# A change to a kernel

A Trainium2 kernel in raw Bass for eight cores. Each change is traced through the code before it is run; then its result is given, and at the end why.

## The inputs

From the reference program:

~~~python
kernel_name = 'mk_conv_preact_d2_conv_nchw512_e6a6fe'
~~~

The reference program's inputs, by name, type and shape, before any split over the cores:

~~~text
x: float32 [16, 512, 64, 64]
L0_conv_K_w: float32 [49, 512]
L0_conv_K_b: float32 [49]
L0_conv_conv0_w: float32 [512, 512]
L0_conv_conv0_b: float32 [512]
L0_conv_ln_w: float32 [512, 7, 7]
L0_conv_ln_b: float32 [512, 7, 7]
L0_conv_conv1_w: float32 [512, 512]
L0_conv_conv1_b: float32 [512]
L1_conv_WA: float32 [128, 512]
L1_conv_bA: float32 [128]
L1_conv_WB: float32 [128, 512]
L1_conv_bB: float32 [128]
L1_conv_WV: float32 [128, 512]
L1_conv_bV: float32 [128]
L1_conv_WR: float32 [512, 128]
L1_conv_bR: float32 [512]
~~~

## The kernel

This version passes the check below. Parts that the changes do not touch are left out, as marked.

~~~python
from contextlib import ExitStack
import concourse.bass as bass
from concourse import mybir
F32 = mybir.dt.float32
F16 = mybir.dt.float16
ALU = mybir.AluOpType
ACT = mybir.ActivationFunctionType
AX = mybir.AxisListType
P = 128
CORES = 8
BATCH_ALL, C, H, W = 16, 512, 64, 64
B = BATCH_ALL // CORES
HW = H * W
CT = C // P
K = 7
KK = K * K
SV, SH = 8, 4
PHASES = SV * SH
AV, AH = H // SV, W // SH
PIX = AV * AH
PHASED = PHASES * 2 * PIX
CHUNK = 512
CHUNKS = HW // CHUNK
GC = P // PHASES
PACK = CHUNK // PIX
PC = GC * PACK
PACKS = C // PC
PPT = P // PC
PAIR = 2
PAIRS = PACKS // PAIR
NT = HW // P
EB, FB = 2, 3
SROW = 12
ROWS = EB * SV
RROW = 2 * ROWS * SROW
# ... lines 36 to 43 left out
ADDS = SH
GROUP = C // 32
MID = C // 4
QKV = 3 * MID
EPS = 1e-5
K_SCALE = 256.0
W_SCALE = 32.0
F_SCALE = 8.0
X_RING, R_RING, T_RING, Y_RING, B_RING = 3, 3, 2, 2, 4
OUTS = CT * CHUNKS
O_RING, O_LEAD = 8, 5
XS_SIZE = 4096
LAST_OUT = 2
RAW_SLOTS = 6
NR = 4
LAG = 4
AHEAD = 3
ADD_AT, MEASURE_AT = 5, 6
POOL_ADDS = 2
MEAN_AT, VAR_AT = 2 * PPT - 1, 2 * PPT + 2
Y_HALF = PPT // 2
Y_FIRST, Y_SECOND = PPT - 2, PPT + 1
HIGHS_AT = {2 * PPT + 3 + m: (m,) for m in range(CHUNKS)} | {
# ... lines 67 to 78 stand in the diff
        return before + (t + 1 if i == 0 else 1)
    return before + (CT if i == 0 else 1) + t + 1
def tile_at(k, position):
    t, n = divmod(k - position, PPT)
    return t if n == 0 and t >= 0 else None
def qkv_bank(nt):
    return EARLY_BANK if nt == NR else nt % NR
# ... lines 86 to 91 left out
class Chain:
    def __init__(self, eng, sem):
        self.eng, self.sem, self.n = eng, sem, 0
    def after(self, ins):
        self.step(ins)
        self.eng.wait_ge(self.sem, self.n)
    def step(self, ins):
        self.n += 1
        ins.then_inc(self.sem, 1)
def conv_attention_program(nc, x, KwT, Kb, c0T, c0b, lnw, lnb, c1T, c1b, w1T, b1, WRT, bR, out):
    with ExitStack() as ctx:
        def sb(name, shape, dt):
            return ctx.enter_context(nc.sbuf_tensor(name, shape, dt))
        def sem(name):
            return ctx.enter_context(nc.semaphore(name))
        X = sb("X", [P, CT, HW], F32)
        N = sb("N", [P, CT * NROW], F16)
        YN = sb("YN", [P, HW], F32)
        CW = YN[:, :].bitcast(F16).rearrange("p (l h t o) -> p l h t o", l=2, h=2, t=CT)
        CWD = nc.dram_tensor("conv_weights", [P, 2 * HW], F16)
        V = YN[:, :]
        W1 = N[:, CT * PHASED:CT * PHASED + 2 * CT * QKV]
        W1h, W1l = (W1[:, k * CT * QKV:(k + 1) * CT * QKV].rearrange("p (t o) -> p t o", t=CT) for k in range(2))
        WR = N[:, CT * PHASED + 2 * CT * QKV:CT * PHASED + 2 * CT * QKV + 2 * C].bitcast(F32)
        assert CT * PHASED + 2 * CT * QKV + 2 * C <= CT * NROW
        S_AT, S_RING = PHASED, 2
        T1_AT = S_AT + S_RING * SREC
        assert T1_AT + PACK * TOEP <= (CT - 1) * PHASED
        W1f = N[:, (CT - 1) * PHASED:(CT - 1) * PHASED + 2 * CT * QKV].bitcast(F32).rearrange("p (t k) -> p t k", t=CT)
        XS = sb("XS", [P, XS_SIZE], F16)
        XT = XS[:, 0:NR * 2 * C].rearrange("p (r n) -> p r n", r=NR)
        GT = XS[:, 0:2 * C].bitcast(F32)
        GD = XS[:, 2 * C:2 * C + 2 * MID].bitcast(F32)
        RAW = sb("RAW", [P, (R_RING - 1) * PAIR * PACK * RROW], F16)
        ARENA = PACK * TOEP + PAIR * PACK * RROW
        TW = sb("TW", [P, ARENA], F16)
        YS = sb("YS", [P, Y_RING, CHUNK], F32)
        CWf = RAW[:, 0:2 * CT * C].bitcast(F32).rearrange("p (t o) -> p t o", t=CT)
        raw = RAW[:, :]
# ... lines 131 to 136 stand in the diff
        FRD = nc.dram_tensor("filters", [C, SREC], F16)
        ND = nc.dram_tensor("normalized", [C, NROW], F16)
        YD = nc.dram_tensor("convolved", [C, HW], F32)
        X1D = nc.dram_tensor("layer0", [C, HW], F32)
        layer0 = X1D.ap().rearrange("(t p) n -> p t n", p=P)
# ... lines 142 to 144 left out
        EX = arena[:, 2 * NT * KK:4 * NT * KK].rearrange("p (n h k) -> p n h k", h=2, k=KK)
        TB = arena[:, 0:NR * 2 * QKV].bitcast(F32).rearrange("p (r n) -> p r n", r=NR)
        AE = arena[:, NR * 2 * QKV:NR * 4 * QKV].bitcast(F32).rearrange("p (r n) -> p r n", r=NR)
        tail = max(4 * NT * KK, NR * 4 * QKV)
        assert tail + 4 * CHUNK <= ARENA and Y_RING == 2 and NR == 4
        XN = [YS[:, 0, :], YS[:, 1, :],
              arena[:, tail:tail + 2 * CHUNK].bitcast(F32), arena[:, tail + 2 * CHUNK:tail + 4 * CHUNK].bitcast(F32)]
        XN1 = [N[:, CT * PHASED - (r + 1) * 2 * CHUNK:CT * PHASED - r * 2 * CHUNK].bitcast(F32) for r in range(NR)]
        xs_used = X_RING * PACK * XROW
        assert xs_used + 2 * CT * KK <= XS_SIZE
        FH, FL = (XS[:, k:k + CT * KK].rearrange("p (t k) -> p t k", t=CT) for k in (xs_used, xs_used + CT * KK))
        KTh, KTl = sb("KTh", [P, CT, KK], F16), sb("KTl", [P, CT, KK], F16)
# ... lines 157 to 162 stand in the diff
        GM = sb("GM", [P, P], F32)
        ONE = sb("ONE", [P, P], F32)
        GSEL, QM, SCM = sb("GSEL", [P, P], F32), sb("QM", [P, P // GC], F32), sb("SCM", [P, C // GC], F32)
        F0, F1 = sb("F0", [P, CT, KK], F32), sb("F1", [P, CT, KK], F32)
        ST = sb("ST", [P, CT, 8, 6], F32)
        MV = sb("MV", [P, CT, 2], F32)
        NS = sb("NS", [P, 6, CT], F32)
        NRM = sb("NRM", [P, 2, CT], F32)
        MX4 = F1
        MX, MC, DG = sb("MX", [P, KK], F32), sb("MC", [P, 1], F32), sb("DG", [P, KK], F32)
        SE, RD = sb("SE", [P, KK], F32), sb("RD", [P, KK], F32)
        SCR = F0[:, :, :].rearrange("p t k -> p (t k)")[:, 0:C // GC]
        SC, RSC = sb("SC", [P, CT], F32), sb("RSC", [P, CT], F32)
        MC4 = RSC[:, :]
        NM, SS, RR = (sb(n, [P, NR, 2], F32) for n in ("NM", "SS", "RR"))
        bank = [ctx.enter_context(nc.psum_tensor(f"bank{k}", [P, 512], F32)) for k in range(8)]
        half = [b[:, :].bitcast(F16) for b in bank]
# ... lines 180 to 184 left out
        x1_in = [sem(f"x1_in{s}") for s in range(O_RING)]
        out_stored = [sem(f"out_stored{s}") for s in range(O_RING)]
# ... lines 187 to 195 left out
        xn_ready, hi_ready, lo_ready = sem("xn_ready"), sem("hi_ready"), sem("lo_ready")
# ... lines 197 to 212 left out
        raw_first, raw_in = sem("raw_first"), [sem(f"raw_in{k}") for k in range(R_RING)]
# ... lines 214 to 217 left out
        toep_ready = sem("toep_ready")
        pack_done = sem("pack_done")
        ys_ready = sem("ys_ready")
        y_out = [sem(f"y_out{k}") for k in range(Y_RING)]
        y_in = sem("y_in")
# ... lines 223 to 228 stand in the diff
        block = ctx.enter_context(nc.Block())
        def apart(eng):
            eng.sem_inc(turnstile, 1)
        def rows(t, k):
            return bass.AP(X, t * HW + (k + SV // 2) % SV * W, [[CT * HW, P], [SV * W, AV], [1, W]])
        def by_column(v):
            return v.rearrange("p (n v) -> p v n", v=SH)
        def plane(layer, t, q, lo):
            if layer == 0:
                return (t * PHASES + q) * XROW + lo * XPART + (AH if q < PHASES // 2 else 0)
            return t * PHASED + (q * 2 + lo) * PIX
        def phased(layer, t, k, lo):
            return bass.AP(N, plane(layer, t, k * SH, lo),
# ... lines 242 to 251 left out
        def pixels(layer, t, nt, lo):
            return bass.AP(N, plane(layer, t, nt, lo), [[CT * NROW, P], [1, PIX]])
# ... lines 254 to 267 left out
        def y_in_place(p0, p1, g):
            return bass.AP(YN, (p0 * PC + g) * HW, [[GC * HW, (p1 - p0) * PACK], [HW // SV, SV], [1, HW // SV]])
        def y_landed(i, t):
            return (i * (2 * CT + 1) + 2 * t + 2 + (t == CT - 1)) * GC * 16
        def y_stored(t, p0, p1, g):
            return bass.AP(YD, (t * P + p0 * PC) * HW + g * SH * PIX,
                           [[P * PIX, (p1 - p0) * PACK], [GC * SH * PIX, SV], [1, SH * PIX]])
        def uses(ring, k, of=PACKS):
# ... lines 276 to 278 left out
        def _(sp):
# ... lines 280 to 285 left out
            def fetch(i, k):
                t, j = divmod(k, CHUNKS)
                sp.wait_ge(out_stored[k % O_RING], (i * (OUTS // O_RING) + k // O_RING + 1) * 16)
                sp.dma_start(STG[k % O_RING], layer0[:, t, j * CHUNK:(j + 1) * CHUNK]
                             ).then_inc(x1_in[k % O_RING], 16)
            for r in range(O_RING):
                sp.sem_inc(out_stored[r], 16)
# ... lines 293 to 300 left out
            def image(i, more):
# ... lines 302 to 317 left out
                if i == 0:
# ... lines 319 to 322 left out
                    sp.dma_start(CWD.ap(), YN[:, :].bitcast(F16)).then_inc(cw_stored, 16)
                else:
                    sp.wait_ge(o_done, (i + 1) * OUTS)
                    sp.dma_start(YN[:, :].bitcast(F16), CWD.ap()).then_inc(cw_in, 16)
# ... lines 327 to 330 left out
                def fetch_x(k):
                    if k >= X_RING:
                        sp.wait_ge(pack_done, i * PACKS + k - X_RING + 1)
# ... lines 334 to 336 left out
                def fetch_filters(n):
                    if n >= R_RING:
                        sp.wait_ge(toep_ready, (i * PACKS + (n - R_RING + 1) * PAIR) * GC)
                    for g in range(GC):
                        for h in range(2):
                            if n == 0:
                                sp.dma_start(filters_in_slot(1, 1, g, h), filters_stored(1, 1, g)).then_inc(raw_in[0], 16)
                            else:
                                sp.dma_start(filters_in_slot(n * PAIR, PAIR, g, h), filters_stored(n * PAIR, PAIR, g)
                                             ).then_inc(raw_in[n % R_RING], 16)
# ... lines 347 to 353 left out
                store_filters(0, 0, PAIR * PC, fr_first_stored)
                store_filters(0, PAIR * PC, P, fr_stored[0])
                sp.wait_ge(raw_zeroed, (i + 1) * 2)
                apart(sp)
                sp.wait_ge(fr_first_stored, (i + 1) * 16)
                for g in range(GC // 2):
                    for h in range(2):
                        sp.dma_start(filters_in_slot(0, 1, g, h), filters_stored(0, 1, g)).then_inc(raw_first, 16)
                for k in range(PACKS):
                    if k in FR_STORE_AT:
                        store_filters(FR_STORE_AT.index(k) + 1, 0, P, fr_stored[FR_STORE_AT.index(k) + 1])
                    ahead = k + PAIR
                    if k == 0:
                        fetch_filters(0)
                        sp.wait_ge(fr_stored[0], (i + 1) * 16)
                        apart(sp)
                    if k % PAIR == 0 and ahead < PACKS:
                        if ahead % PPT == 0:
                            sp.wait_ge(fr_stored[ahead // PPT], (i + 1) * 16)
                            apart(sp)
                        fetch_filters(ahead // PAIR)
                    if k >= X_RING:
                        fetch_x(k)
                    if k == PPT + 7:
# ... lines 378 to 401 stand in the diff
                        dst = out[i, t * P:(t + 1) * P, j * CHUNK:(j + 1) * CHUNK]
                        sp.dma_start(dst, STG[k % O_RING]).then_inc(out_stored[k % O_RING], 16)
                        if O_RING <= k + O_LEAD < OUTS:
                            fetch(i, k + O_LEAD)
                else:
                    for k in range(0, OUTS, LAST_OUT):
                        t, j = divmod(k, CHUNKS)
                        sp.wait_ge(o_added, (i + 1) * OUTS + k + LAST_OUT)
                        at = slice(j * CHUNK, (j + LAST_OUT) * CHUNK)
# ... lines 411 to 414 left out
            for r in range(O_RING):
                sp.wait_ge(out_stored[r], ((B - 1) * (OUTS // O_RING) + 1) * 16)
            sp.wait_ge(last_stored, OUTS // LAST_OUT * 16)
        @block.gpsimd
        def _(pool):
            n = 0
            def put(ins):
                nonlocal n
                n += 1
                ins.then_inc(pool_const, 1)
                pool.wait_ge(pool_const, n)
            put(pool.memset(ID[:, :], 0.0))
            put(pool.affine_select(out=ID[:, :], in_=ID[:, :], compare_op=ALU.not_equal, fill=1.0, base=0,
                                   pattern=[[-1, P]], channel_multiplier=1))
            put(pool.tensor_copy(IDh[:, :], ID[:, :]))
            put(pool.memset(ONE[:, :], 1.0))
            for m, size, wide, value in ((GM, GROUP, GROUP, 1.0 / GROUP),):
                v = m[:, :].rearrange("p (a b) -> p a b", b=wide)
                put(pool.memset(m[:, :], value))
                put(pool.affine_select(out=v, in_=v, compare_op=ALU.is_ge, fill=0.0, base=0,
                                       pattern=[[-size, P // size], [0, wide]], channel_multiplier=1))
# ... lines 436 to 441 stand in the diff
                if ph == 0:
                    pool.wait_ge(norm_ready, scales(i, 1, t))
                    apart(pool)
                if m >= NR and m != (CT - 1) * CHUNKS:
                    pool.wait_ge(lo_ready, i * 32 + m - NR + 1)
                    apart(pool)
                pool.tensor_scalar(slot(m), piece(t, ph), NRM[:, 0, t:t + 1], NRM[:, 1, t:t + 1],
                                   ALU.mult, ALU.add).then_inc(xn_ready, 1)
            def normalize0(i, k):
                ph, t = tile_of(i, k)
                if k >= NR:
                    pool.wait_ge(lo0_ready[1], i * 16 + (k - NR) // 2 + 1)
                    apart(pool)
                pool.tensor_scalar(XN[k % NR].rearrange("p (a w) -> p a w", w=W), rows(t, ph), NRM[:, 0, t:t + 1],
                                   NRM[:, 1, t:t + 1], ALU.mult, ALU.add).then_inc(xn0_ready[1], 1)
            def low0(i, k):
                ph, t = tile_of(i, k)
                pool.wait_ge(hi0_ready, i * 32 + k + 1)
                pool.tensor_tensor(phased(0, t, ph, 1), by_column(XN[k % NR]), phased(0, t, ph, 0),
                                   ALU.subtract).then_inc(lo0_ready[1], 1)
            def low(i, m):
                t, ph = divmod(m, CHUNKS)
                pool.tensor_tensor(phased(1, t, ph, 1), by_tile(slot(m)), phased(1, t, ph, 0),
                                   ALU.subtract).then_inc(lo_ready, 1)
            def add_last_tile(i):
                add(i, CT - 1, range(SH - 1, SH))
            def add(i, t, cols):
                pool.wait_ge(y_in, y_landed(i, t))
                apart(pool)
                for c in cols:
                    xv, yv = residual(t, c)
                    pool.tensor_tensor(xv, xv, yv, ALU.add).then_inc(x1_added, 1)
            def scaled(i, nt):
# ... lines 475 to 477 left out
                pool.tensor_scalar(AE[:, s, 2 * MID:], AE[:, s, 2 * MID:], RR[:, s, 1:2], None, ALU.mult).then_inc(v_scaled, 1)
# ... lines 479 to 482 left out
            def split_image(i):
# ... lines 484 to 490 left out
                for a in range(0, whole, run):
                    pool.wait_ge(norm_ready, scales(i, 0, a // CHUNKS))
                    apart(pool)
                    if i:
                        pool.wait_ge(lo_ready, i * 32)
# ... lines 496 to 505 left out
            def image(i, more):
                pool.wait_ge(nd_stored, (2 * i + 1) * CT * 16)
                apart(pool)
                pool.wait_ge(t_done, (i + 1) * NT)
                pool.memset(N[:, S_AT:S_AT + S_RING * SREC].bitcast(F32), 0.0).then_inc(s_zeroed, 1)
                for r in range(RAW_SLOTS):
                    pool.wait_ge(out_stored[r], (i * (OUTS // O_RING) + 1) * 16)
                    apart(pool)
                if i == 0:
                    pool.wait_ge(cw_split, 2)
                    apart(pool)
                pool.memset(RAW[:, :].bitcast(F32), 0.0).then_inc(raw_zeroed, 1)
                pool.wait_ge(filters_done, (i + 1) * NT)
                apart(pool)
                pool.wait_ge(mx_in, i * 3 + 3)
                pool.memset(TW[:, 0:PACK * TOEP].bitcast(F32), 0.0).then_inc(t_zeroed, 1)
                pool.memset(TW[:, PACK * TOEP:ARENA].bitcast(F32), 0.0).then_inc(raw_zeroed, 1)
                pool.memset(N[:, T1_AT:T1_AT + PACK * TOEP].bitcast(F32), 0.0).then_inc(t_zeroed, 1)
# ... lines 524 to 526 left out
                apart(pool)
                normalize(i, 0)
                for m in range(SHARED):
                    normalize(i, m + 1)
                    pool.wait_ge(xn_ready, i * 32 + m + 1)
# ... lines 532 to 538 stand in the diff
                for m in range(before_add, (CT - 1) * CHUNKS + NR):
                    normalize(i, m)
                for nt in range(NT):
                    if nt < CHUNKS - NR:
                        normalize(i, (CT - 1) * CHUNKS + NR + nt)
# ... lines 544 to 548 left out
            def conv_weights(layer):
                h, l = (CW[:, layer, lo, :, :] for lo in range(2))
                pool.wait_ge(c_in, (layer + 1) * 16)
                pool.tensor_scalar(CWf, CWf, K_SCALE, None, ALU.mult).then_inc(cw_high, 1)
# ... lines 553 to 555 left out
                pool.tensor_tensor(l, CWf, h, ALU.subtract).then_inc(cw_split, 1)
# ... lines 557 to 563 left out
        def _(act):
            act.wait_ge(pool_const, POOL_CONST)
            roots = 0
            def root(t0, n):
                nonlocal roots
                roots += 1
                act.wait_ge(var_ready, roots)
                act.activation(NS[:, 3, t0:t0 + n], NS[:, 2, t0:t0 + n], ACT.Sqrt).then_inc(root_ready, 1)
            def normal(o, x, t):
                return act.activation(o, x, ACT.Identity, scale=NRM[:, 0, t:t + 1], bias=NRM[:, 1, t:t + 1])
            def high(i, m):
                t, ph = divmod(m, CHUNKS)
                if ph == 0:
                    act.wait_ge(norm_ready, scales(i, 1, t))
                    if t == CT - 1:
                        apart(act)
                        act.wait_ge(lo_ready, i * 32 + m)
                normal(phased(1, t, ph, 0), by_tile(piece(t, ph)), t).then_inc(hi_ready, 1)
# ... lines 582 to 586 left out
            def high0(i, k):
                ph, t = tile_of(i, k)
                act.wait_ge(xn0_ready[pool_normalizes(k)], normalized(i, k))
                act.activation(phased(0, t, ph, 0), by_column(XN[k % NR]), ACT.Copy).then_inc(hi0_ready, 1)
            def transposed(i, nt):
# ... lines 592 to 594 left out
                if nt == 2:
                    act.wait_ge(out_stored[6], (i * (OUTS // O_RING) + 1) * 16)
                act.activation(XT[:, nt % NR, :], half[T_BANK[nt % NR]], ACT.Copy).then_inc(t_read[0], 1)
            def split_image(i):
                whole = CT * CHUNKS
                run = CHUNKS if i == 0 else whole
                for a in range(0, whole, run):
# ... lines 602 to 605 left out
                    if a == 0:
# ... lines 607 to 609 left out
                        if i:
                            act.wait_ge(lo_ready, i * 32)
# ... lines 612 to 626 left out
            def image(i, more):
                transposed(i, 0)
                transposed(i, 2)
                for j in range(4):
# ... lines 631 to 634 left out
                    act.activation(EX[:, at, 0, :], LG[:, at, :], ACT.Copy).then_inc(eh_ready, 1)
# ... lines 636 to 639 left out
                act.activation(SCM[:, :], bank[5][:, 0:C // GC], ACT.Copy).then_inc(sc_ready, 1)
# ... lines 641 to 647 left out
                def fetch_y(t, p0, p1, groups):
                    for s in range(Y_RING):
                        stored = i * PACKS + t * PPT + p1
                        act.wait_ge(y_out[s], (stored + Y_RING - 1 - s) // Y_RING * 16)
                        apart(act)
                    for g in groups:
                        act.dma_start(y_in_place(p0, p1, g), y_stored(t, p0, p1, g)).then_inc(y_in, 16)
                for k in range(PACKS):
                    c, s = i * PACKS + k, k % Y_RING
                    act.wait_ge(pack_done, c + 1)
                    if c >= Y_RING:
                        act.wait_ge(y_out[s], (c // Y_RING) * 16)
                    for grp in range(PACK):
                        at, n = slice(grp * PIX, (grp + 1) * PIX), k * PACK + grp
                        act.activation(YS[:, s, at], bank[k % B_RING][:, at], ACT.Copy,
                                       scale=SCM[:, n:n + 1]).then_inc(ys_ready, 1)
                    act.wait_ge(ys_ready, (c + 1) * PACK)
                    act.dma_start(bass.AP(YD, k * PC * HW, [[PIX, P], [P * PIX, PACK], [1, PIX]]),
                                  YS[:, s, :].rearrange("p (g n) -> p g n", g=PACK)).then_inc(y_out[s], 16)
                    if tile_at(k, Y_FIRST) is not None:
                        if k < PPT and i == 0:
                            act.wait_ge(cw_stored, 16)
                            apart(act)
                        act.wait_ge(x1_added, (i * CT + tile_at(k, Y_FIRST) + 1) * ADDS)
# ... lines 672 to 679 stand in the diff
                        if m == CHUNKS:
                            for u in range(CT):
                                act.wait_ge(fr_stored[u], (i + 1) * 16)
                                apart(act)
# ... lines 684 to 694 stand in the diff
                    act.activation(AE[:, s, 0:MID], TB[:, s, 0:MID], ACT.Copy, scale=RR[:, s, 0:1]).then_inc(a_scaled, 1)
                def v_out(q):
                    act.wait_ge(v_done, i * NT + 4 * q + 4)
                    act.activation(YN[:, q * CHUNK:(q + 1) * CHUNK], bank[5 + q % 2][:, :], ACT.Copy).then_inc(v_read, 1)
                for nt in range(NT):
                    s = nt % NR
                    if nt < CHUNKS - AHEAD:
                        high(i, (CT - 1) * CHUNKS + AHEAD + nt)
# ... lines 703 to 705 left out
                    for m in range(2):
                        at = slice((m + 1) * MID, (m + 2) * MID)
                        act.activation(AE[:, s, at], TB[:, s, at], ACT.Exp, bias=NM[:, s, m:m + 1],
# ... lines 709 to 715 left out
                if more:
                    root(0, CT)
# ... lines 718 to 725 left out
        def _(v):
            ch = Chain(v, dve)
            v.sem_inc(x1_added, ADDS)
            v.sem_inc(o_added, OUTS)
            v.wait_ge(pool_const, POOL_CONST)
# ... lines 731 to 739 left out
            def mean_in(t0, n):
# ... lines 741 to 747 left out
                v.sem_inc(stats_in, 1)
            def spread_in(t0, n, avg):
# ... lines 750 to 756 left out
                v.sem_inc(stats_in, 1)
# ... lines 758 to 770 left out
            def scale_out(t0, n):
# ... lines 772 to 775 left out
                v.sem_inc(norm_ready, 1)
# ... lines 777 to 784 left out
            def low0(i, k):
                ph, t = tile_of(i, k)
                v.wait_ge(hi0_ready, i * 32 + k + 1)
                v.tensor_tensor(phased(0, t, ph, 1), by_column(XN[k % NR]), phased(0, t, ph, 0),
                                ALU.subtract).then_inc(lo0_ready[k % 2], 1)
            def low(i, m):
# ... lines 791 to 794 left out
                v.tensor_tensor(phased(1, t, ph, 1), by_tile(slot(m)), phased(1, t, ph, 0),
                                ALU.subtract).then_inc(lo_ready, 1)
            def logits(i, j):
                v.wait_ge(lg_done, i * 4 + j + 1)
                v.scalar_tensor_tensor(
                    out=LG[:, j * 8:(j + 1) * 8, :], in0=bank[LG_BANK[i > 0][j]][:, 0:8 * KK].rearrange("p (n k) -> p n k", k=KK),
                    scalar=1.0 / K_SCALE, in1=KB[:, :].unsqueeze(1).to_broadcast([P, 8, KK]),
                    op0=ALU.mult, op1=ALU.add).then_inc(lg_read, 1)
# ... lines 803 to 807 left out
            def transposed(i, nt):
# ... lines 809 to 811 left out
                if nt == 3:
                    v.wait_ge(out_stored[7], (i * (OUTS // O_RING) + 1) * 16)
# ... lines 814 to 831 left out
            def first_image():
# ... lines 833 to 836 left out
                v.sem_inc(kt_split, 1)
# ... lines 838 to 857 left out
            def image(i, more):
# ... lines 859 to 861 left out
                v.sem_inc(mx_in, 1)
# ... lines 863 to 866 left out
                v.sem_inc(mx_in, 1)
                v.wait_ge(mx_pe, i * 3 + 2)
                for j in range(5):
                    at = slice(j * 8, (j + 1) * 8)
                    if j < 4:
                        v.tensor_tensor(LG[:, at, :], LG[:, at, :], bank[5][:, 0:KK].unsqueeze(1).to_broadcast([P, 8, KK]),
                                        ALU.subtract).then_inc(lg_shifted, 1)
                    if j >= 1:
                        at = slice((j - 1) * 8, j * 8)
                        v.wait_ge(eh_ready, i * 4 + j)
                        v.tensor_tensor(EX[:, at, 1, :], LG[:, at, :], EX[:, at, 0, :], ALU.subtract).then_inc(el_ready, 1)
# ... lines 878 to 880 left out
                v.sem_inc(mx_in, 1)
# ... lines 882 to 889 left out
                v.tensor_tensor(FH[:, :, :], acc, RD[:, :].unsqueeze(1).to_broadcast([P, CT, KK]), ALU.mult).then_inc(f_in, 1)
                ch.after(v.tensor_tensor(F0[:, :, :], acc, RD[:, :].unsqueeze(1).to_broadcast([P, CT, KK]), ALU.mult))
                v.wait_ge(f_in, i * 4 + 1)
                v.tensor_tensor(FL[:, :, :], F0[:, :, :], FH[:, :, :], ALU.subtract).then_inc(f_in, 1)
# ... lines 894 to 900 left out
                v.sem_inc(stats_in, 1)
# ... lines 902 to 908 left out
                v.tensor_scalar(FH[:, :, :], F1[:, :, :], 0.0, F_SCALE, ALU.max, ALU.mult).then_inc(f_in, 1)
                ch.after(v.tensor_scalar(F0[:, :, :], F1[:, :, :], 0.0, F_SCALE, ALU.max, ALU.mult))
                v.wait_ge(f_in, i * 4 + 3)
                v.tensor_tensor(FL[:, :, :], F0[:, :, :], FH[:, :, :], ALU.subtract).then_inc(f_in, 1)
# ... lines 913 to 934 left out
                ch.after(v.tensor_tensor(SCR.rearrange("p (t n) -> p t n", t=CT),
                                         QM[:, :].unsqueeze(1).to_broadcast([P, CT, P // GC]),
                                         SC[:, :].unsqueeze(2).to_broadcast([P, CT, P // GC]), ALU.mult))
                v.sem_inc(sc_in, 1)
                spread_taps(1)
                def build(k):
                    n = k // PAIR
                    if k == 0:
                        v.wait_ge(raw_first, (i + 1) * 2 * GC * 16)
                    elif k == 1 or k % PAIR == 0:
                        per_image, used = uses(R_RING, n, PAIRS)
                        v.wait_ge(raw_in[n % R_RING], (i * per_image + used + 1) * 2 * GC * 16)
                    if k < T_RING:
                        v.wait_ge(t_zeroed, i * 2 + k + 1)
                    else:
                        v.wait_ge(pack_done, i * PACKS + k - T_RING + 1)
                    home, rp, r_at = raw_slot(k)
                    into, tp, t_at = toeplitz(k)
                    for g in range(GC):
                        v.tensor_copy(
                            bass.AP(into, g * PHASES * tp + t_at + g * SH,
                                    [[tp, PHASES], [TOEP, PACK], [ROWS * GC * SH, 2 * FB], [GC * SH, ROWS], [1, SH]]),
                            bass.AP(home, g * PHASES * rp + r_at,
                                    [[rp, PHASES], [RROW, PACK], [SH, 2 * FB], [2 * SROW, ROWS], [1, SH]])
                        ).then_inc(toep_ready, 1)
                def add(t, cols):
                    for c in cols:
                        xv, yv = residual(t, c)
# ... lines 963 to 968 stand in the diff
                        measure(t, k)
                for k in range(PACKS):
                    build(k)
                    t, n = divmod(k, PPT)
                    if k in SPREAD_TAPS_AT:
                        spread_taps(SPREAD_TAPS_AT[k])
                    if t:
# ... lines 976 to 982 left out
                        if n == PPT - 1 and t == CT - 1:
                            measure_x1(t - 1, range(CHUNKS))
                    if tile_at(k, MEAN_AT) is not None:
                        mean_in(tile_at(k, MEAN_AT), 1)
                    if tile_at(k, VAR_AT - 1) is not None:
                        spread_in(tile_at(k, VAR_AT - 1), 1, 1.0)
                    if tile_at(k, VAR_AT) is not None:
                        variance(tile_at(k, VAR_AT), 1, 1.0)
                    if tile_at(k, VAR_AT + 1) is not None:
                        scale_out(tile_at(k, VAR_AT + 1), 1)
                    if k == 2 * PPT + 2:
                        v.wait_ge(w1_in, (i + 1) * 32)
                        ch.step(v.tensor_scalar(W1h, W1f, W_SCALE, None, ALU.mult))
                    if k == 2 * PPT + 3:
# ... lines 997 to 1002 stand in the diff
                    low(i, m)
                variance(CT - 2, 1, 1.0)
                for m in range(SHARED + LOWS_MEANWHILE, SHARED + 2 * LOWS_MEANWHILE):
                    low(i, m)
                scale_out(CT - 2, 1)
                for m in range(SHARED + 2 * LOWS_MEANWHILE, (CT - 2) * CHUNKS + LOWS_EARLY):
# ... lines 1009 to 1012 left out
                def lows_meanwhile(step):
                    a = (CT - 2) * CHUNKS + LOWS_EARLY + step * LOWS_MEANWHILE
                    for m in range(a, min(a + LOWS_MEANWHILE, (CT - 1) * CHUNKS)):
                        low(i, m)
                norm(CT - 1, 1, lows_meanwhile)
                for m in range((CT - 1) * CHUNKS, (CT - 1) * CHUNKS + AHEAD):
# ... lines 1019 to 1021 left out
                    v.wait_ge(exp_done, (i * NT + nt + 1) * 2)
                    v.reciprocal(RR[:, s, :], SS[:, s, :]).then_inc(rr_ready, 1)
                measures = [(t, k) for t in range(CT) for k in range(CHUNKS)] if more else []
                for nt in range(NT):
                    s = nt % NR
# ... lines 1027 to 1033 stand in the diff
                                    negate=True).then_inc(nm_ready, 1)
                    if nt < CHUNKS - AHEAD:
                        low(i, (CT - 1) * CHUNKS + AHEAD + nt)
                    if nt >= 1:
                        sums(nt - 1)
# ... lines 1039 to 1041 left out
                    if more and nt == X_MEAN_AT:
                        assert not measures
# ... lines 1044 to 1050 left out
                ch.after(v.tensor_copy(GD, bank[4][:, 0:MID]))
                v.sem_inc(gt_in, 1)
# ... lines 1053 to 1055 left out
                ch.after(v.tensor_copy(GT, bank[7][:, :]))
                v.sem_inc(gt_in, 1)
                def add_out(k):
                    r = k % O_RING
                    v.wait_ge(x1_in[r], (i * (OUTS // O_RING) + k // O_RING + 1) * 16)
# ... lines 1061 to 1080 left out
        def _(pe):
            pe.wait_ge(pool_const, POOL_CONST)
            pe.sem_inc(o_done, OUTS)
            averages = 0
            def average_mean(m, t0, n):
                nonlocal averages
                averages += 1
                pe.wait_ge(stats_in, 2 * averages - 1)
                pe.matmul(bank[7][:, CT + t0:CT + t0 + n], m[:, :], MV[:, t0:t0 + n, 1], start=True, stop=False,
                          skip_group_check=True)
                pe.matmul(bank[7][:, t0:t0 + n], m[:, :], MV[:, t0:t0 + n, 0], start=False, stop=True,
                          skip_group_check=True).then_inc(stats_pe, 1)
            def average_spread(m, t0, n):
                pe.wait_ge(stats_in, 2 * averages)
                pe.matmul(bank[7][:, CT + t0:CT + t0 + n], m[:, :], NS[:, 1, t0:t0 + n], start=False, stop=True,
                          skip_group_check=True).then_inc(stats_pe, 1)
            def average(m, t0, n):
                average_mean(m, t0, n)
                average_spread(m, t0, n)
            def logits_tile(t):
# ... lines 1101 to 1103 left out
                for nt in range(NT):
                    j, k = divmod(nt, 8)
                    o = bank[LG_BANK[0][j]][:, k * KK:(k + 1) * KK]
                    for lo, wt in ((0, KTh), (0, KTl), (1, KTh)):
                        first = t == 0 and k == 0 and lo == 0 and wt is KTh
                        mm = pe.matmul(o, pixels(0, t, nt, lo), wt[:, t, :], start=first,
                                       stop=(t == CT - 1 and lo == 1), skip_group_check=True)
                    if t == CT - 1 and k == 7:
                        mm.then_inc(lg_done, 1)
            def logits_image(i, product):
                for nt in range(NT):
# ... lines 1115 to 1123 left out
                    for t in range(CT):
                        for lo, wt in ((0, KTh), (0, KTl), (1, KTh)):
                            mm = pe.matmul(o, pixels(0, t, nt, lo), wt[:, t, :],
                                           start=(t == 0 and lo == 0 and wt is KTh), stop=(t == CT - 1 and lo == 1))
                    if k == 7:
                        mm.then_inc(lg_done, 1)
            def image(i, more):
                pe.wait_ge(o_added, (i + 1) * OUTS)
                def turn(nt):
                    if nt < NR and T_BANK[nt] in LG_BANK[i > 0]:
                        last = max(j for j in range(4) if LG_BANK[i > 0][j] == T_BANK[nt])
                        pe.wait_ge(lg_read, i * 4 + last + 1)
                    if nt >= NR:
                        pe.wait_ge(t_read[nt % 2], i * (NT // 2) + nt // 2 - 1)
                    for t in range(CT):
                        for lo in range(2):
                            a = (t * 2 + lo) * P
                            mm = pe.transpose(half[T_BANK[nt % NR]][:, a:a + P], pixels(0, t, nt, lo), IDh[:, :])
                    mm.then_inc(t_done, 1)
# ... lines 1143 to 1146 left out
                pe.transpose(bank[5][0:KK, 0:P], MX[:, :], ID[:, :]).then_inc(mx_pe, 1)
                pe.wait_ge(mx_in, i * 3 + 2)
                pe.matmul(bank[5][:, 0:KK], ONE[0:KK, :], DG[0:KK, :], start=True, stop=True).then_inc(mx_pe, 1)
                for nt in range(NT):
# ... lines 1151 to 1153 left out
                    for t in range(CT):
                        for lo, e in ((0, 0), (0, 1), (1, 0)):
                            a = (t * 2 + lo) * P
                            mm = pe.matmul(bank[4][:, t * KK:(t + 1) * KK], XT[:, nt % NR, a:a + P], EX[:, nt, e, :],
                                           start=(nt == 0 and t == 0 and lo == 0 and e == 0), stop=(nt == NT - 1 and lo == 1),
                                           skip_group_check=True)
                    mm.then_inc(filters_done, 1)
                    if nt == SUM_AT:
                        pe.wait_ge(mx_in, i * 3 + 3)
                        pe.matmul(bank[5][:, 0:KK], ONE[:, :], SE[:, :], start=True, stop=True).then_inc(mx_pe, 1)
                    if nt + NR - 1 < NT:
                        turn(nt + NR - 1)
                for layer in range(2):
# ... lines 1167 to 1179 left out
                    for o in range(CT):
                        for t in range(CT):
                            mm = pe.matmul(bank[6][:, o * KK:(o + 1) * KK], CW[:, layer, 0, t, o * P:(o + 1) * P], FL[:, t, :],
                                           start=False, stop=(t == CT - 1), skip_group_check=True)
                    mm.then_inc(f_pe, 1)
# ... lines 1185 to 1187 left out
                pe.matmul(bank[5][:, 0:C // GC], GSEL[:, :], SCR, start=True, stop=True).then_inc(sc_pe, 1)
                for k in range(PACKS):
# ... lines 1190 to 1192 left out
                    if c >= B_RING:
                        pe.wait_ge(ys_ready, (c - B_RING + 1) * PACK)
                    pe.wait_ge(toep_ready, (c + 1) * GC)
                    home, tp, t_at = toeplitz(k)
                    for grp in range(PACK):
                        blocks = [(e, f) for f in (1, 0, 2) for e in range(EB)]
                        for n, (e, f) in enumerate(blocks):
                            b0, nb = max(0, 1 - f), AH - abs(f - 1)
                            o = bass.AP(bank[k % B_RING], grp * PIX + b0, [[CHUNK, P], [AH, AV], [1, nb]])
                            for wl, xl in ((0, 0), (0, 1), (1, 0)):
                                at = t_at + grp * TOEP + ((wl * FB + FB - 1 - f) * EB + EB - 1 - e) * P
                                lhs = bass.AP(home, at, [[tp, P], [1, P]])
                                at = (k % X_RING * PACK + grp) * XROW + e * AH + xl * XPART + b0 + f - 1
                                rhs = bass.AP(XS, at, [[XS_SIZE, P], [AH, AV], [1, nb]])
                                mm = pe.matmul(o, lhs, rhs, start=(n == 0 and wl == 0 and xl == 0),
                                               stop=(n == len(blocks) - 1 and wl == 1))
                    mm.then_inc(pack_done, 1)
                    if k < PACKS - 1 and tile_at(k, MEAN_AT) is not None:
                        average_mean(GM, tile_at(k, MEAN_AT), 1)
                    if tile_at(k, MEAN_AT + 1) is not None:
                        average_spread(GM, tile_at(k, MEAN_AT + 1), 1)
                average(GM, CT - 2, 1)
                def attend(nt):
                    s, q = nt % NR, nt // 4
                    pe.wait_ge(a_scaled, i * NT + nt + 1)
                    pe.wait_ge(v_scaled, i * NT + nt + 1)
                    pe.matmul(bank[4][:, 0:MID], AE[:, s, 0:MID], AE[:, s, MID:2 * MID], start=(nt == 0),
                              stop=(nt == NT - 1)).then_inc(gd_done, 1)
                    if nt % 4 == 0 and q >= 2:
# ... lines 1222 to 1250 stand in the diff
                    if more and nt == X_MEAN_AT + 3:
                        average_spread(GM, 0, CT)
                    if nt >= LAG:
                        attend(nt - LAG)
                for nt in range(NT - LAG, NT):
                    attend(nt)
                pe.wait_ge(gt_in, i * 2 + 1)
                pe.matmul(bank[7][:, :], GD, WR, start=True, stop=True).then_inc(gt_pe, 1)
                pe.wait_ge(gt_in, i * 2 + 2)
                pe.wait_ge(v_read, i * 8 + 8)
                def product(k):
# ... lines 1262 to 1266 left out
                    pe.matmul(bank[O_BANK[k % 4]][:, :], GT[:, t * P:(t + 1) * P], V[:, j * CHUNK:(j + 1) * CHUNK],
# ... lines 1268 to 1275 left out
            for t in range(CT):
                average(GM, t, 1)
                if t == 0:
                    pe.wait_ge(kt_split, 1)
                else:
                    logits_tile(t - 1)
            logits_tile(CT - 1)
# ... lines 1283 to 1289 stand in the diff
LG_BANK = ((0, 1, 2, 3), (0, 1, 0, 1))
def kernel(**inputs):
    import numpy as np
    import concourse.bacc as bacc
    from concourse.bass_utils import run_bass_kernel_spmd
# ... lines 1295 to 1303 left out
    weights = {
# ... lines 1305 to 1313 left out
        "b1": np.concatenate([a(L1 + "bA"), a(L1 + "bB"), a(L1 + "bV")]).reshape(1, QKV),
# ... lines 1315 to 1325 left out
~~~

## The check

Each version is built for the chip and then run in the instruction-level simulator with its race detector on. The run must end, and the outputs must be finite and agree with the reference within bounds. A version can fail by a data race, a semaphore race, a deadlock, NaN or inf, wrong values, a read of memory that it has not written, or a refusal by the build. The simulator fills memory that was never written with NaN and refuses most reads of bytes that still belong to an earlier tile.

## Change 1, to the kernel above

~~~diff
--- before.py
+++ after.py
@@ -67,12 +67,16 @@
     3 * PPT + 4 + m: (CHUNKS + 2 * m, CHUNKS + 2 * m + 1) for m in range(CHUNKS // 2)}
 FR_STORE_AT = (1, 6, 12)
 SPREAD_TAPS_AT = {4: 2, 10: 3}
-SHARED, LOWS_MEANWHILE, LOWS_EARLY = CHUNKS + 2, 2, 3
+SHARED, LOWS_MEANWHILE, LOWS_EARLY = CHUNKS + 2, 2, 2
 assert LOWS_EARLY + 3 * LOWS_MEANWHILE >= CHUNKS and SHARED + 2 * LOWS_MEANWHILE <= (CT - 2) * CHUNKS
 X_MEAN_AT = 28
 SUM_AT = 16
 DVE_ODD_PIECE = (0, CT * CHUNKS - 1)
 PREFILL = NR + 1
+PARTIAL = 12
+MEAN_PART, SPREAD_PART = 5, 7
+P_BANK = (4, 5)
+PIECES = 3
 def scales(i, layer, t):
     before = 0 if i == 0 else 2 * CT + (i - 1) * (CT + 1)
     if layer == 0:
@@ -131,6 +135,10 @@
         assert RAW_SLOTS * CHUNK * 2 <= (R_RING - 1) * PAIR * PACK * RROW
         STG = [raw[:, k * 2 * CHUNK:(k + 1) * 2 * CHUNK].bitcast(F32) for k in range(RAW_SLOTS)] + [
             XS[:, k * 2 * CHUNK:(k + 1) * 2 * CHUNK].bitcast(F32) for k in (2, 3)]
+        IN_RAW = (R_RING - 1) * PAIR * PACK * RROW // (2 * QKV)
+        assert (PARTIAL - IN_RAW) * 2 * QKV <= XS_SIZE
+        PART = [raw[:, k * 2 * QKV:(k + 1) * 2 * QKV].bitcast(F32) for k in range(IN_RAW)] + [
+            XS[:, k * 2 * QKV:(k + 1) * 2 * QKV].bitcast(F32) for k in range(PARTIAL - IN_RAW)]
         FROW = K * SROW
         FRW = CT * 2 * FROW + SH
         FR = sb("FR", [P, FRW], F16)
@@ -157,6 +165,7 @@
         LW, LB = sb("LW", [P, CT, KK], F32), sb("LB", [P, CT, KK], F32)
         KB = sb("KB", [P, KK], F32)
         B1 = sb("B1", [P, QKV], F32)
+        B1P, SEL = sb("B1P", [P, QKV], F16), sb("SEL", [P, P], F16)
         C0B, C1B, RB = sb("C0B", [P, CT], F32), sb("C1B", [P, CT], F32), sb("RB", [P, CT], F32)
         ID = sb("ID", [P, P], F32)
         IDh = sb("IDh", [P, P], F16)
@@ -223,6 +232,7 @@
         x1_added = sem("x1_added")
         ab_done, tb_ready, nm_ready, exp_done = (sem(n) for n in ("ab_done", "tb_ready", "nm_ready", "exp_done"))
         a_scaled, v_scaled = sem("a_scaled"), sem("v_scaled")
+        b1_split, part_done, part_read = sem("b1_split"), sem("part_done"), sem("part_read")
         gd_done, v_done, v_read = sem("gd_done"), sem("v_done"), sem("v_read")
         gt_in, gt_pe = sem("gt_in"), sem("gt_pe")
         o_done, o_added = sem("o_done"), sem("o_added")
@@ -378,24 +388,36 @@
                         sp.dma_start(W1f, w1T).then_inc(w1_in, 16)
                         sp.dma_start(WR, WRT).then_inc(w1_in, 16)
                 for s in range(Y_RING):
+                    sp.wait_ge(y_out[s], ((i + 1) * PACKS - Y_RING) // Y_RING * 16)
+                    apart(sp)
+                sp.wait_ge(x1_added, (i + 1) * CT * ADDS)
+                apart(sp)
+                for g in range(GC):
+                    sp.dma_start(y_in_place(Y_HALF, PPT - 2, g), y_stored(CT - 1, Y_HALF, PPT - 2, g)).then_inc(y_in, 16)
+                for s in range(Y_RING):
                     sp.wait_ge(y_out[s], (i + 1) * PACKS // Y_RING * 16)
                     apart(sp)
                 for g in range(GC // 2, GC):
                     sp.dma_start(y_in_place(PPT - 2, PPT, g), y_stored(CT - 1, PPT - 2, PPT, g)).then_inc(y_in, 16)
                 if more:
-                    sp.wait_ge(x1_added, ((i + 1) * CT + 1) * ADDS)
+                    sp.wait_ge(y_in, y_landed(i, CT - 1))
+                    apart(sp)
                     for t in range(CT):
+                        sp.wait_ge(x1_added, (i * CT + t + 2) * ADDS)
+                        apart(sp)
                         sp.dma_start(layer0[:, t, :], X[:, t, :]).then_inc(x1_stored, 16)
                     sp.wait_ge(x1_stored, (i + 1) * CT * 16)
                     apart(sp)
-                    for k in range(O_RING):
-                        fetch(i, k)
                     sp.wait_ge(xn_ready, (i + 1) * 32)
                     apart(sp)
                     sp.wait_ge(hi_ready, (i + 1) * 32)
                     for t in range(CT):
                         for h in range(2):
                             load(i + 1, t, h)
+                    sp.wait_ge(tb_ready, i * NT + PREFILL + PARTIAL)
+                    apart(sp)
+                    for k in range(O_RING):
+                        fetch(i, k)
                     for k in range(OUTS):
                         t, j = divmod(k, CHUNKS)
                         sp.wait_ge(o_added, (i + 1) * OUTS + k + 1)
@@ -436,6 +458,10 @@
                 put(pool.affine_select(out=v, in_=v, compare_op=ALU.is_ge, fill=0.0, base=size - 1,
                                        pattern=[[size, P // size], [0, wide]], channel_multiplier=-1))
             put(pool.memset(FR[:, :], 0.0))
+            put(pool.memset(B1P[:, :], 0.0))
+            put(pool.memset(SEL[:, :], 0.0))
+            for k in range(PIECES):
+                put(pool.memset(SEL[32 * k:32 * k + 1, :], 1.0))
             assert n == POOL_CONST
             def normalize(i, m):
                 t, ph = divmod(m, CHUNKS)
@@ -532,7 +558,7 @@
                     apart(pool)
                     pool.wait_ge(hi_ready, i * 32 + m + 1)
                     low(i, m)
-                before_add = (CT - 2) * CHUNKS + LOWS_EARLY + NR
+                before_add = (CT - 2) * CHUNKS + NR
                 for m in range(SHARED + 1, before_add):
                     normalize(i, m)
                 add_last_tile(i)
@@ -672,8 +698,6 @@
                         fetch_y(tile_at(k, Y_FIRST), 0, Y_HALF, range(GC))
                     if tile_at(k, Y_SECOND) is not None:
                         fetch_y(tile_at(k, Y_SECOND), Y_HALF, PPT, range(GC))
-                    if k == PACKS - 1:
-                        fetch_y(CT - 1, Y_HALF, PPT - 2, range(GC))
                     if tile_at(k, VAR_AT - 1) is not None:
                         root(tile_at(k, VAR_AT - 1), 1)
                     for m in HIGHS_AT.get(k, ()):
@@ -684,11 +708,18 @@
                         high(i, m)
                 root(CT - 2, 1)
                 fetch_y(CT - 1, PPT - 2, PPT, range(GC // 2))
-                for m in range(2 * CHUNKS, (CT - 1) * CHUNKS):
+                for m in range(2 * CHUNKS, 2 * CHUNKS + 2):
                     high(i, m)
-                root(CT - 1, 1)
-                for m in range((CT - 1) * CHUNKS, (CT - 1) * CHUNKS + AHEAD):
-                    high(i, m)
+                for j in range(PARTIAL):
+                    act.wait_ge(part_done, i * PARTIAL + j + 1)
+                    act.activation(PART[j], bank[P_BANK[j % 2]][:, 0:QKV], ACT.Copy, scale=1.0 / W_SCALE
+                                   ).then_inc(part_read, 1)
+                    if j < CHUNKS - 2:
+                        high(i, 2 * CHUNKS + 2 + j)
+                    if j == SPREAD_PART:
+                        root(CT - 1, 1)
+                    if j >= PARTIAL - AHEAD:
+                        high(i, (CT - 1) * CHUNKS + j - PARTIAL + AHEAD)
                 def a_scale(nt):
                     s = nt % NR
                     act.wait_ge(rr_ready, i * NT + nt + 1)
@@ -963,6 +994,15 @@
                         v.tensor_tensor(xv, xv, yv, ALU.add).then_inc(x1_added, 1)
                 def y_whole(t):
                     v.wait_ge(y_in, y_landed(i, t))
+                def split_bias():
+                    left, h = W1f[:, 0, :], W1f[:, 1, :].bitcast(F16)[:, 0:QKV]
+                    ch.after(v.tensor_scalar(left, B1[:, :], W_SCALE, None, ALU.mult))
+                    for p in range(PIECES):
+                        row = slice(32 * p, 32 * p + 1)
+                        ch.after(v.tensor_copy(h, left))
+                        ch.step(v.tensor_copy(B1P[row, :], h[row, :]))
+                        ch.after(v.tensor_tensor(left, left, h, ALU.subtract))
+                    v.sem_inc(b1_split, 1)
                 def measure_x1(t, ks):
                     v.wait_ge(x1_added, (i * CT + t + 2) * ADDS)
                     for k in ks:
@@ -997,6 +1037,8 @@
                         v.wait_ge(dve, ch.n)
                         ch.after(v.scalar_tensor_tensor(out=W1l, in0=W1f, scalar=W_SCALE, in1=W1h, op0=ALU.mult, op1=ALU.subtract))
                         v.sem_inc(w1_split, 1)
+                    if i == 0 and k == 2 * PPT + 4:
+                        split_bias()
                 v.wait_ge(lo_ready, i * 32 + SHARED)
                 spread_in(CT - 2, 1, 1.0)
                 for m in range(SHARED, SHARED + LOWS_MEANWHILE):
@@ -1027,7 +1069,11 @@
                     v.wait_ge(ab_done, i * NT + nt + 1)
                     if nt >= NR:
                         v.wait_ge(a_scaled, i * NT + nt - NR + 1)
-                    v.scalar_tensor_tensor(out=TB[:, s, :], in0=bank[qkv_bank(nt)][:, 0:QKV], scalar=1.0 / W_SCALE, in1=B1[:, :],
+                    rest = B1[:, :]
+                    if PREFILL <= nt < PREFILL + PARTIAL:
+                        v.wait_ge(part_read, i * PARTIAL + nt - PREFILL + 1)
+                        rest = PART[nt - PREFILL]
+                    v.scalar_tensor_tensor(out=TB[:, s, :], in0=bank[qkv_bank(nt)][:, 0:QKV], scalar=1.0 / W_SCALE, in1=rest,
                                            op0=ALU.mult, op1=ALU.add).then_inc(tb_ready, 1)
                     v.wait_ge(tb_ready, i * NT + nt + 1)
                     v.tensor_reduce(NM[:, s, :], TB[:, s, MID:].rearrange("p (m k) -> p m k", m=2), AX.X, ALU.max,
@@ -1222,29 +1268,51 @@
                         pe.wait_ge(v_read, i * 8 + q - 1)
                     pe.transpose(bank[5 + q % 2][:, (nt % 4) * P:(nt % 4 + 1) * P], AE[:, s, 2 * MID:],
                                  ID[:, :]).then_inc(v_done, 1)
-                def mix(nt, tiles):
+                def mix(o, nt, tiles, fresh, last):
                     for t in tiles:
                         for lo, wt in ((0, W1h), (0, W1l), (1, W1h)):
-                            mm = pe.matmul(bank[qkv_bank(nt)][:, 0:QKV], pixels(1, t, nt, lo), wt[:, t, :],
-                                           start=(t == 0 and lo == 0 and wt is W1h), stop=(t == CT - 1 and lo == 1))
+                            mm = pe.matmul(o, pixels(1, t, nt, lo), wt[:, t, :],
+                                           start=(fresh and t == tiles[0] and lo == 0 and wt is W1h),
+                                           stop=(last and t == tiles[-1] and lo == 1))
                     return mm
+                def qkv(nt):
+                    return bank[qkv_bank(nt)][:, 0:QKV]
+                def partial(j):
+                    nt, o = PREFILL + j, bank[P_BANK[j % 2]][:, 0:QKV]
+                    pe.wait_ge(lo_ready, i * 32 + (CT - 3) * CHUNKS + nt // 4 + 1)
+                    if j >= 2:
+                        pe.wait_ge(part_read, i * PARTIAL + j - 1)
+                    pe.matmul(o, SEL[:, :], B1P[:, :], start=True, stop=False)
+                    mix(o, nt, range(CT - 2), False, True).then_inc(part_done, 1)
                 pe.wait_ge(w1_split, i + 1)
                 pe.wait_ge(w1_in, (i + 1) * 32)
                 pe.wait_ge(ys_ready, (i + 1) * PACKS * PACK)
                 early_phases = (PREFILL - 1) // SH + 1
                 pe.wait_ge(lo_ready, i * 32 + (CT - 3) * CHUNKS + early_phases)
                 for nt in range(PREFILL):
-                    mix(nt, range(CT - 2))
-                average(GM, CT - 1, 1)
-                pe.wait_ge(lo_ready, i * 32 + (CT - 2) * CHUNKS + early_phases)
-                for nt in range(PREFILL):
-                    mix(nt, range(CT - 2, CT - 1))
+                    mix(qkv(nt), nt, range(CT - 2), True, False)
+                pe.wait_ge(b1_split, 1)
+                for j in range(PARTIAL):
+                    partial(j)
+                    if j == MEAN_PART:
+                        pe.wait_ge(lo_ready, i * 32 + (CT - 2) * CHUNKS + early_phases)
+                        for nt in range(PREFILL):
+                            mix(qkv(nt), nt, range(CT - 2, CT - 1), False, False)
+                        average_mean(GM, CT - 1, 1)
+                    if j == SPREAD_PART:
+                        average_spread(GM, CT - 1, 1)
+                pe.wait_ge(part_read, (i + 1) * PARTIAL)
                 for nt in range(NT):
                     if nt >= PREFILL:
                         pe.wait_ge(tb_ready, i * NT + nt - NR + 1)
                     if nt % 4 == 0:
                         pe.wait_ge(lo_ready, i * 32 + (CT - 1) * CHUNKS + nt // 4 + 1)
-                    mm = mix(nt, range(CT) if nt >= PREFILL else range(CT - 1, CT))
+                    if nt < PREFILL:
+                        mm = mix(qkv(nt), nt, range(CT - 1, CT), False, True)
+                    elif nt < PREFILL + PARTIAL:
+                        mm = mix(qkv(nt), nt, range(CT - 2, CT), True, True)
+                    else:
+                        mm = mix(qkv(nt), nt, range(CT), True, True)
                     mm.then_inc(ab_done, 1)
                     if more and nt == X_MEAN_AT + 2:
                         average_mean(GM, 0, CT)
@@ -1283,7 +1351,7 @@
             for i in range(B - 1):
                 image(i, True)
             image(B - 1, False)
-POOL_CONST = 4 + 3 + 1
+POOL_CONST = 4 + 3 + 1 + 2 + PIECES
 O_BANK = (2, 3, 5, 6)
 T_BANK = (2, 3, 0, 1)
 EARLY_BANK = 6
~~~

### Trace

1. The hunks in order.
 - Constants: `LOWS_EARLY` 3 to 2; `PARTIAL=12`, `P_BANK=(4,5)`, `PIECES=3`.
 - `PART`: twelve [128,384] fp32 views over `RAW` and `XS`.
 - New `B1P`, `SEL`, and semaphores `b1_split`, `part_done`, `part_read`.
 - SP: takes over one Y fetch, stores X per tile, and moves `fetch(i,k)` behind `tb_ready`.
 - Pool: five more memsets; `before_add` 23 to 20.
 - ACT: Y fetch removed; tile-2 highs, the root and the first tile-3 highs are interleaved with evacuation of the partials.
 - DVE: `split_bias`, and `PART` as `in1` for nt 5..16.
 - PE: `mix` takes a destination; `partial` is added; averages are split.
 - `POOL_CONST` grows by 5.

2. Sizes. PHASES=32, PIX=128, GC=4, PACK=4, PC=16, PACKS=32, PPT=8, QKV=384. ROWS=16, RROW=384, so `RAW` is 2*2*4*384=6144 halves. `IN_RAW`=6144//768=8; four parts in `XS` take 3072 of 4096. New SBUF is 768+256=1024 bytes. Does it fit? X 65536, YN 16384, XS 8192, RAW 12288, YS 4096 are printed. With the asserts' implied NROW=9216, N is 73728; TOEP=1536 makes TW 18432. These total 198656. Visible small tensors add about 12.9 KB, giving about 211.5 KB against about 212,800. The Trainium skill gives about 208 KiB usable. It fits by roughly 1.3 KB before padding; NROW and TOEP sit in left-out lines.

3. Pool constants. Old count 4+3+1=8; two memsets plus three rows 0, 32, 64 make 13, equal to `POOL_CONST`. PE and DVE wait for that count, so `SEL` and the zeroed `B1P` are ready.

4. `split_bias` uses `W1f` as scratch. Is `W1f` still needed? At k=19 `W1l` reads it under `ch.after`; the scratch runs at k=20, in image 0 only. `W1f` covers N halves 24576..27648; XN1 starts at 28672. Tile-3 highs write there only after `lo_ready` 24, whose DVE lows follow the split. Each pass copies left to h, copies one row to `B1P`, and subtracts; the next write of h follows a wait covering the stepped copy. Row copies keep the same partition. `SEL` transposed times `B1P` sums three fp16 pieces of 32*bias. Where DVE first waits for the `B1` load is left out.

5. PE `partial(0)`: nt=5, `lo_ready` 8+1+1=10. Middle j=6: nt=11, 11. Last j=11: nt=16, 13. Each covers tile 1's phase nt//4. The bias matmul has start; `mix` has fresh False, last True. Are banks 4 and 5 free? Bank 4 was read by DVE into the filters PE consumed through `f_in`; bank 5 was read by ACT into `SCM`, behind `ys_ready`. Bank reuse: j=2 waits `part_read` 1, j=11 waits 10. `attend` uses banks 4..6 only after `pe.wait_ge(part_read, (i + 1) * PARTIAL)`. The Trainium skill's PSUM page says two engines in one bank and quadrant collide; these waits separate them.

6. Accumulation. Prefill nt 0..4 starts in banks 0..3 and 6 at t=0, continues with tile 2, ends with tile 3. A `first_mm` clears only its own bank, so partials in 4 and 5 leave the prefill sums alone. Bank 7's mean and later spread are alone there. For nt 5..16, tiles 2..3 begin fresh and DVE adds `PART`, already divided by 32 with the bias; nt 17 and later use all tiles and `B1`. The arithmetic closes.

7. Can the new chain deadlock? ACT makes highs 16, 17, then per j: copy, high 18+j for j<6. DVE lows before the last tile's norm run through 17, so `lo_ready` 18 is met. After partial 5, PE waits for exactly 16+2=18, then for DVE's mean. ACT j=5 needs only `part_done` 6, signalled earlier, and emits high 23. The meanwhile lows 18..23 therefore have their highs.

8. Spread: partial 7 waits `part_read` 6, then PE waits for `spread_in`; ACT at j=7 has already released `part_read` 8 and waits in `root`. DVE needs highs up to 23 only, so the variance arrives. ACT j=9..11 makes highs 24..26, for which `lo_ready` 24 is reachable by the assert 2+6>=8. No cycle closes.

9. Pool: normalize 19 waits `lo_ready` 16, reached before DVE's adds; then the last-tile add; then normalize 20 waits 17, and 23 waits 20. DVE's lows 16, 17 use slots already normalized. The smaller `before_add` matches the later highs; the add does not depend on a blocked low.

10. Y fetch on SP. Packs 28 and 29 need `y_out` 15 per image: (32-2)//2=15. ACT issues the next DMA on one `y_out` only after the earlier count, so partial increments cannot mix. `x1_added` at 4*ADDS, with the initial ADDS, means tiles 0..2 are added, so `YN` is free. `y_in` for tile 3: 4 first half, 4 from SP, 2 ACT and 2 SP, matching y_landed's 9*GC*16.

11. X storing: `x1_added` (t+2)*ADDS, ending at 5*ADDS for tile 3, the old total. The stores' reads of X precede `x1_stored`, which precedes the reload.

12. Does writing `PART` overtake readers? ACT has waited every `pack_done`, which follows `toep_ready`, so `RAW` and `XS` reads are over. STG fetches overwrite the same bytes, but follow `tb_ready` i*32+17, after nt=16 consumed `PART[11]`. GD and GT follow DVE's own waited reads. Image 1's RAW memset waits on `out_stored` of stores that came after those fetches. The X load for image 1 precedes the fetch, so the measures DVE needs inside nt<17 are not held behind `tb_ready`. This closes.

13. Weighing: the riskiest access is `PART` aliasing `RAW`/`XS`, closed by `sp.wait_ge(tb_ready, i * NT + PREFILL + PARTIAL)` before the fetches. Remaining doubt lies in the left-out `B1` wait and the tight space. A pass is expected.

Verdict before the run: it passes the check (chance of passing: 75 in 100).

### Result

The version passed the check. It also gave the right result on a Trainium2 chip.

## Why change 1 passed

A near version failed with a data race:

~~~text
RaceCondition: Single-core race (core 0)
WRITE(YN) without proper synchronization with prior op READ(YN) which is DVE instruction #348, but this WRITE is only synchronized with DVE instructions through #347. The current op is SDMA packets on HWDGE queue of SP (qSPDynamicHW) engines 0,1,2,3,4,5,6,7 (#194 on engine 0).
Prior Instruction I-3766 : DVE TensorTensor wait:S[y_in]>=384 out=[dt.float32@X_set+8192:[[16384, 128], [64, 8], [512, 8], [4, 16]]] in=[dt.float32@X_set+8192:[[16384, 128], [64, 8], [512, 8], [4, 16]], dt.float32@YN_set:[[4096, 128], [512, 8], [1, 128]]] op=AluOpType.add  update:S[x1_added]++1
[cut]
~~~

From that version to this one:

~~~diff
--- before.py
+++ after.py
@@ -391,4 +391,6 @@
                     sp.wait_ge(y_out[s], ((i + 1) * PACKS - Y_RING) // Y_RING * 16)
                     apart(sp)
+                sp.wait_ge(x1_added, (i + 1) * CT * ADDS)
+                apart(sp)
                 for g in range(GC):
                     sp.dma_start(y_in_place(Y_HALF, PPT - 2, g), y_stored(CT - 1, Y_HALF, PPT - 2, g)).then_inc(y_in, 16)
~~~

The place most easily broken is the Y fetch moved from ACT to SP. It rewrites part of `YN` with tile 3 while DVE may still be adding tile 2 from it.

On ACT the removed `fetch_y(CT - 1, Y_HALF, PPT - 2, range(GC))` ran at k=31. It stood behind the k=30 wait `act.wait_ge(x1_added, (i * CT + tile_at(k, Y_FIRST) + 1) * ADDS)`, in the same program. SP inherits none of that order.

The line that restores it is `sp.wait_ge(x1_added, (i + 1) * CT * ADDS)`. In image 0 it waits for 16: the initial 4 plus four column adds for each of tiles 0, 1 and 2.

The near version lacks exactly this wait and its `apart(sp)`. Its message names a DVE add that waits `y_in` 384, which is `y_landed(0, 2)` = 6*4*16. It works on `X_set+8192`, tile 2, and reads `YN`. The racing write is an SP DMA on engines 0 to 7. That fits the outer count (6-4)*4 = 8 of `y_in_place(Y_HALF, PPT - 2, g)`, since the Trainium skill's DMA page derives the engine count from that dimension.

The `y_out` waits before this fetch, at 15, cover packs 28 and 29, whose stores ACT issues before its k=30 wait, so they do not order DVE's tile 2 reads of `YN`. The later SP fetch of packs 30 and 31 has the same outer count, but it waits for pack 31's store, which ACT issues after that wait. The deciding rule is in the code and the message: a DMA's rewrite must be synchronized with the last compute reader, here by a wait for its increment.

The trace in hindsight. Step 10 decided it: "`x1_added` at 4*ADDS, with the initial ADDS, means tiles 0..2 are added, so `YN` is free" is the very order whose absence raced. Step 13 ranked the `PART` aliasing as riskiest instead; no run shown here removes its `tb_ready` wait, so the need for that line is not tested.



Step 2's margin of about 1.3 KB and step 4's open wait for the `B1` load rested on left-out lines. The build, the simulator and the chip result settle both for this version.

To carry over. When a DMA that refills a shared buffer moves to another issuing engine, list the waits that stood earlier in the old engine's program, and check that the new engine waits for the last reader's count, not only for the data's source.
